# A change to a kernel

A Trainium2 kernel in raw Bass. Each change is traced through the code before it is run; then its result is given, and at the end why.

## The inputs

The reference program's inputs, by name, type and shape:

~~~text
x: float32 [32, 32, 512]
ctx_768: float32 [32, 257, 384]
mask_BxS_bk0: bool [32, 32]
L0_xattn_Wq: float32 [512, 512]
L0_xattn_Wkv: float32 [1024, 384]
L0_attn_Wq: float32 [512, 1024]
L0_attn_bq: float32 [1024]
L0_attn_Wk: float32 [512, 1024]
L0_attn_bk: float32 [1024]
L0_attn_Wv: float32 [512, 1024]
L0_attn_bv: float32 [1024]
L0_attn_Wb: float32 [512, 16]
L0_attn_bb: float32 [16]
L0_attn_Wfd: float32 [512, 16]
L0_attn_bfd: float32 [16]
L0_attn_fast_decay_bias: float32 [16]
L0_attn_Wsd: float32 [512, 16]
L0_attn_bsd: float32 [16]
L0_attn_slow_decay_bias: float32 [16]
L0_attn_Wfg: float32 [512, 16]
L0_attn_bfg: float32 [16]
L0_attn_Wsg: float32 [512, 16]
L0_attn_bsg: float32 [16]
L0_attn_Wg: float32 [512, 1024]
L0_attn_bg: float32 [1024]
L0_attn_onorm_w: float32 [64]
L0_attn_Wo: float32 [1024, 512]
L0_attn_bo: float32 [512]
L0_attn_resonance_flux: float32 []
L0_ffn_router_w: float32 [512, 8]
L0_ffn_gate_proj: float32 [8, 512, 1408]
L0_ffn_up_proj: float32 [8, 512, 1408]
L0_ffn_down_proj: float32 [8, 1408, 512]
~~~

## The kernel

This version passes the check below. Parts that the changes do not touch are left out, as marked.

~~~python
from contextlib import ExitStack, contextmanager
import concourse.bass as bass
from concourse import mybir
F32 = mybir.dt.float32
F32R = mybir.dt.float32r
U8 = mybir.dt.uint8
I32 = mybir.dt.int32
ALU = mybir.AluOpType
ACT = mybir.ActivationFunctionType
AX = mybir.AxisListType
P = 128
B, N, C = 32, 32, 512
TOK = B * N
NT = TOK // P
BT = P // N
KC = C // P
M, CY = 257, 384
KY = CY // P
HX, DX = 16, 32
HG = P // DX
H, DK = 16, 64
HC = H * DK // P
HALF = TOK // 2
TH = HALF // P
SG = B * H // P
BS = P // H
W = 8
NZ = 10
QT = BS * N
# ... lines 30 to 32 left out
E, F = 8, 1408
FC = F // P
BLK = 256
RING = 4
NB = -(-F // BLK)
TILES = (2 * TOK + E * (P - 1)) // P
NG = 5
# ... lines 40 to 43 left out
    def sem(name):
        made.append(nc.alloc_semaphore(name))
        return made[-1]
# ... lines 47 to 49 left out
class Chain:
    def __init__(self, eng, sem):
        self.eng, self.sem, self.n, self.base = eng, sem, 0, 0
    def link(self, ins):
        self.n += 1
        ins.then_inc(self.sem, 1)
        self.eng.wait_ge(self.sem, self.base + self.n)
def layer_norm(nc, tag, x_nat, xnT, ident, psum, row_scale=None, residual_T=None, before=None, after=None, xn=None):
    with ExitStack() as ctx:
        sb = lambda name, shape: ctx.enter_context(nc.sbuf_tensor(tag + name, shape, F32))
        sem = lambda name: ctx.enter_context(nc.semaphore(tag + name))
        stats, mv = sb("stats", [P, NT, 6]), sb("mv", [P, NT, 2])
        var, std, rs = sb("var", [P, NT]), sb("std", [P, NT]), sb("rs", [P, NT])
        xn = xn if xn is not None else sb("xn", [P, NT, C])
        own, added, res_ready, var_ready, std_ready = sem("own"), sem("added"), sem("res"), sem("varr"), sem("stdr")
        xn_ready, tr_done, copied = sem("xnr"), sem("tr"), sem("cp")
        b = before or {}
        with nc.Block() as block:
            @block.sync
            def _(sp):
                if "sync" in b:
                    b["sync"](sp)
            @block.gpsimd
            def _(pool):
                if "gpsimd" in b:
                    b["gpsimd"](pool)
            @block.vector
            def _(dve):
# ... lines 78 to 95 left out
                for t in range(NT):
                    nc.vector.tensor_scalar(xn[:, t, :], x_nat[:, t, :], mv[:, t, 0:1], rs[:, t:t + 1],
                                            ALU.subtract, ALU.mult).then_inc(xn_ready, 1)
            @block.scalar
            def _(act):
                act.wait_ge(var_ready, 1)
                nc.scalar.activation(std[:, :], var[:, :], ACT.Sqrt).then_inc(std_ready, 1)
                for t in range(NT):
                    act.wait_ge(tr_done, t + 1)
                    nc.scalar.copy(xnT[:, :, t * P:(t + 1) * P],
                                   psum[t % 2].rearrange("p (k n) -> p k n", k=KC)).then_inc(copied, 1)
            @block.tensor
            def _(pe):
                if "tensor" in b:
                    b["tensor"](pe)
                if residual_T is not None:
                    for t in range(NT):
                        if t >= 2:
                            pe.wait_ge(added, t - 1)
                        for k in range(KC):
                            mm = pe.transpose(psum[2 + t % 2][:, k * P:(k + 1) * P],
                                              residual_T[:, k, t * P:(t + 1) * P], ident[:, :])
                        mm.then_inc(res_ready, 1)
                for t in range(NT):
                    pe.wait_ge(xn_ready, t + 1)
                    if t >= 2:
                        pe.wait_ge(copied, t - 1)
                    for k in range(KC):
                        mm = pe.transpose(psum[t % 2][:, k * P:(k + 1) * P], xn[:, t, k * P:(k + 1) * P], ident[:, :])
                    mm.then_inc(tr_done, 1)
                if after is not None:
                    pe.wait_ge(copied, NT)
                    after(pe)
def cross_attention(nc, d, ps, ident, x_nat, xnT, mask_scale):
    with ExitStack() as ctx:
        sb = lambda name, shape: ctx.enter_context(nc.sbuf_tensor(name, shape, F32))
        sem = lambda name: ctx.enter_context(nc.semaphore(name))
        wq = sb("xa_wq", [P, KC, C])
        wkv = sb("xa_wkv", [P, KY, 2 * C])
        ctx_last = sb("ctx_last", [P, KY, B])
        v_last = sb("v_last", [B, C])
# ... lines 137 to 154 stand in the diff
            pool.wait_ge(consts, 1)
            nc.gpsimd.affine_select(out=ident[:, :], in_=ident[:, :], compare_op=ALU.not_equal, fill=1.0, base=0,
                                    pattern=[[-1, P]], channel_multiplier=1).then_inc(consts, 1)
            nc.gpsimd.memset(block_mask[:, :, :], 0.0).then_inc(consts, 1)
            pool.wait_ge(consts, 3)
            for h in range(HG):
                nc.gpsimd.memset(block_mask[h * DX:(h + 1) * DX, h, :], 1.0).then_inc(consts, 1)
        def mask_rows(dve, ch):
# ... lines 163 to 182 stand in the diff
                        pe.wait_ge(q_copied, i - 3)
                    for k in range(KC):
# ... lines 185 to 277 stand in the diff
                        mm.then_inc(t_done, 1)
                def apply(b, s, tail, r4):
                    pe.wait_ge(t_copied, (b + 1) * 3)
# ... lines 281 to 325 stand in the diff
                    if not (isinstance(b, int) and b < 2):
                        dve.wait_ge(s_done, (b - 1) * KC)
                    q = qT[:, :, bass.ds(b * N, N)]
                    nc.vector.tensor_tensor(q_blocks[s][:, :, :, :], q[:, :, None, :].to_broadcast([P, KC, HG, N]),
                                            block_mask[:, None, :, :].to_broadcast([P, KC, HG, N]),
                                            ALU.mult).then_inc(qb_done, 1)
                def maxima(b, s):
                    for c in range(KC):
                        dve.wait_ge(s_done, b * KC + c + 1)
                        nc.vector.tensor_reduce(neg_max[s][:, c:c + 1], ps[c][:, 0:M], AX.X, ALU.max,
                                                negate=True).then_inc(max_done, 1)
                def normalize(b, s):
                    dve.wait_ge(exp_done, (b + 1) * KC)
                    nc.vector.reciprocal(total[s][:, :], total[s][:, :]).then_inc(recip_done, 1)
                    dve.wait_ge(recip_done, b + 1)
# ... lines 341 to 350 stand in the diff
                                            block_mask[:, None, :, :].to_broadcast([P, KC, HG, N]),
                                            ALU.mult).then_inc(masked_done, 1)
                    dve.wait_ge(masked_done, b + 1)
# ... lines 354 to 371 stand in the diff
    with ExitStack() as ctx:
        sb = lambda name, shape: ctx.enter_context(nc.sbuf_tensor(name, shape, F32))
        sem = lambda name: ctx.enter_context(nc.semaphore(name))
        w = [sb(f"pw{n}", [P, KC, H * DK]) for n in "kqv"]
        bias = sb("p_bias", [P, 3, HC])
        w_gates = sb("w_gates", [P, KC, NG * H])
        g_bias, g_bias2 = sb("g_bias", [NG * H, 1]), sb("g_bias2", [NG * H, 1])
        head_cols = sb("head_cols", [P, HC, H])
        kqT = sb("kqT", [P, HC, 2, QT])
        vT = sb("vT", [P, HC, QT])
        q_sq = [sb(f"q_sq{s}", [P, QT]) for s in range(2)]
        gates, qq = sb("gates", [NG * H, QT]), sb("qq", [H, QT])
        gram = [sb(f"gram{s}", [P, HC, 2, 3, N]) for s in range(2)]
        v_row = [sb(f"v_row{s}", [P, H * DK]) for s in range(2)]
        bk, prod = sb("r_bk", [P, N, N]), sb("r_solve", [P, 2 * N * N // 4])
        rkq, inv = sb("r_rkq", [P, 2, N]), sb("r_inv", [P, 2, N])
        bk2, rho, kap, tmp = sb("r_bk2", [P, N]), sb("r_rho", [P, N]), sb("r_kap", [P, N]), sb("r_tmp", [P, N])
        cf, mix = sb("r_cf", [P, N, NZ]), sb("r_mix", [P, 3, NZ])
        half_low = sb("r_half_low", [P, W, W])
        w_in = [sem(f"pw_in{n}") for n in "kqvg"]
        zeroed, consts, bias_done = sem("g_zeroed"), sem("p_consts"), sem("g_bias_done")
        pj_done, pj_used, sq_done, qq_mm, qq_used = sem("pj_done"), sem("pj_used"), sem("sq_done"), sem("qq_mm"), sem("qq_used")
# ... lines 394 to 399 left out
        PJ_BANK = [0, 1, 7]
        SPLIT = 22
        def bc(ap, shape):
            return ap.to_broadcast([P] + shape)
        with nc.Block() as block:
            @block.sync
            def _(sp):
                sp.dma_start(w[0][:, :, :], d["Wk"].rearrange("(k p) n -> p k n", p=P)).then_inc(w_in[0], 16)
                for n, name in enumerate(("bk", "bq", "bv")):
                    sp.dma_start(bias[:, n, :], d[name]).then_inc(w_in[0], 16)
                sp.dma_start(w[1][:, :, :], d["Wq"].rearrange("(k p) n -> p k n", p=P)).then_inc(w_in[1], 16)
                for g, name in enumerate(("b", "fd", "sd", "fg", "sg")):
                    sp.dma_start(w_gates[:, :, g * H:(g + 1) * H],
                                 d["W" + name].rearrange("(k p) h -> p k h", p=P)).then_inc(w_in[3], 16)
                    sp.dma_start(g_bias[g * H:(g + 1) * H, :], d["b" + name]).then_inc(w_in[3], 16)
                sp.wait_ge(zeroed, 1)
                sp.dma_start(g_bias2[H:2 * H, :], d["fast_decay_bias"]).then_inc(w_in[3], 16)
                sp.dma_start(g_bias2[2 * H:3 * H, :], d["slow_decay_bias"]).then_inc(w_in[3], 16)
                sp.dma_start(w[2][:, :, :], d["Wv"].rearrange("(k p) n -> p k n", p=P)).then_inc(w_in[2], 16)
                sp.dma_start(rf[:, :], d["rf"].to_broadcast([P, 1])).then_inc(rf_in, 16)
                for q in range(SG):
# ... lines 421 to 428 left out
                    cols = slice(q * QT, (q + 1) * QT)
                    sp.wait_ge(pj_used, (q + 1) * JOBS)
                    sp.wait_ge(qq_used, q + 1)
                    sp.dma_start(d["gates"][0:NG * H, cols], gates[:, :]).then_inc(gates_out, 16)
                    sp.dma_start(d["gates"][NG * H:(NG + 1) * H, cols], qq[:, :]).then_inc(gates_out, 16)
# ... lines 434 to 436 left out
                    for i in range(BS):
                        b = q * BS + i
                        rows = slice(i * H, (i + 1) * H)
                        sp.dma_start(G[rows, q, :, :, :].rearrange("h i e n -> h i (e n)"),
                                     d["gram"][b * N:(b + 1) * N, :].rearrange("i (h e) -> h i e", h=H)).then_inc(loaded[q], 16)
                        sp.dma_start(gt[rows, q, :, :],
# ... lines 443 to 446 left out
            def _(pool):
                nc.gpsimd.memset(g_bias2[:, :], 0.0).then_inc(zeroed, 1)
                nc.gpsimd.memset(head_cols[:, :, :], 0.0).then_inc(consts, 1)
                pool.wait_ge(consts, 1)
                for c in range(HC):
                    for a in range(2):
                        nc.gpsimd.memset(head_cols[a * DK:(a + 1) * DK, c, 2 * c + a:2 * c + a + 1], 1.0).then_inc(consts, 1)
                pool.wait_ge(consts, 1 + 2 * HC)
                nc.gpsimd.memset(half_low[:, :, :], 0.0).then_inc(masked, 1)
                pool.wait_ge(masked, 1)
                for x in range(W):
                    if x:
                        nc.gpsimd.memset(half_low[:, x, 0:x], 1.0).then_inc(masked, 1)
                    nc.gpsimd.memset(half_low[:, x, x:x + 1], 0.5).then_inc(masked, 1)
# ... lines 461 to 463 left out
            def _(pe):
                def sum_squares(q, c):
                    if q == 0 and c == 0:
                        pe.wait_ge(consts, 1 + 2 * HC)
# ... lines 468 to 472 left out
                for q in range(SG):
                    cols = slice(q * QT, (q + 1) * QT)
                    n = q * JOBS
                    for part in (0, 1, 3, 2):
                        if q == 0:
                            pe.wait_ge(w_in[part], [64, 16, 16, 16 * (2 * NG + 2)][part])
                        for c in range(HC if part < 3 else 1):
                            if n >= 3:
                                pe.wait_ge(pj_used, n - 2)
                            for k in range(KC):
                                if part < 3:
                                    mm = pe.matmul(ps[PJ_BANK[n % 3]][:, 0:QT], w[part][:, k, c * P:(c + 1) * P], xnT[:, k, cols],
                                                   start=(k == 0), stop=(k == KC - 1))
                                else:
                                    mm = pe.matmul(ps[PJ_BANK[n % 3]][0:NG * H, 0:QT], w_gates[:, k, :], xnT[:, k, cols],
                                                   start=(k == 0), stop=(k == KC - 1))
                            mm.then_inc(pj_done, 1)
# ... lines 490 to 496 left out
                    for t in (2 * q, 2 * q + 1):
                        tc = tile_cols(t)
                        for j in range(PAIRS):
# ... lines 500 to 503 left out
                            bank = [ps[2 + 2 * (m % 2)], ps[3 + 2 * (m % 2)]]
                            if j < 4:
                                for i in range(2):
                                    for a in range(2):
                                        rows = slice(a * DK, (a + 1) * DK)
                                        mm = pe.matmul(bank[a][:, i * 2 * P:(i + 1) * 2 * P], kqT[rows, 2 * j + i, 0, tc],
                                                       kqT[rows, 2 * j + i, :, tc], start=True, stop=True)
                            elif j < 6:
                                for i in range(4):
                                    for a in range(2):
                                        rows, c = slice(a * DK, (a + 1) * DK), (j - 4) * 4 + i
                                        mm = pe.matmul(bank[a][:, i * P:(i + 1) * P], vT[rows, c, tc], vT[rows, c, tc],
                                                       start=True, stop=True)
                            else:
                                for c in range(HC):
                                    mm = pe.transpose(bank[c // 4][:, (c % 4) * P:(c % 4 + 1) * P], vT[:, c, tc], ident[:, :])
                            mm.then_inc(pair_done, 1)
            def take_pair(eng, copy, a, t, j):
                m = t * PAIRS + j
                eng.wait_ge(pair_done, m + 1)
                bank = ps[2 + 2 * (m % 2) + a]
                used = pair_dve if a == 0 else pair_act
                if j == 0 and t >= 2:
                    eng.wait_ge(gram_out[t % 2], 16 * (t // 2))
                if j == 6:
                    if t >= 2:
                        eng.wait_ge(v_out[t % 2], 16 * (t // 2))
                    copy(v_row[t % 2][:, a * 512:(a + 1) * 512], bank).then_inc(used, 1)
                    return
                for b in range(BT):
                    rows = slice(b * N, (b + 1) * N)
                    if j < 4:
                        dst = gram[t % 2][rows, 2 * j:2 * j + 2, a, 0:2, :]
                        src = bank.rearrange("p (i e b n) -> p i e b n", i=2, e=2, b=BT)[rows, :, :, b, :]
                    else:
                        dst = gram[t % 2][rows, (j - 4) * 4:(j - 3) * 4, a, 2, :]
                        src = bank.rearrange("p (i b n) -> p i b n", i=4, b=BT)[rows, :, b, :]
                    ins = copy(dst, src)
                ins.then_inc(used, 1)
            @block.scalar
            def _(act):
# ... lines 545 to 547 left out
                for q in range(SG):
# ... lines 549 to 551 left out
                    for part in (0, 1, 3, 2):
                        if part == 3 and q:
                            roots(q - 1)
                        for c in range(HC if part < 3 else 1):
# ... lines 556 to 562 left out
                            else:
                                dst = vT[:, c, :] if part == 2 else kqT[:, c, part, :]
                                nc.scalar.activation(dst, ps[PJ_BANK[n % 3]][:, 0:QT], ACT.Silu,
# ... lines 566 to 572 left out
                    for t in (2 * q, 2 * q + 1):
                        for j in range(PAIRS):
                            take_pair(act, nc.scalar.copy, 1, t, j)
                roots(SG - 1)
            @block.vector
            def _(dve):
# ... lines 579 to 607 left out
                def prepare(g):
# ... lines 609 to 618 left out
                    link(tt(tmp[:, :], beta, kap[:, :], ALU.subtract))
# ... lines 620 to 635 left out
                def solve(g, steps):
                    for i in steps:
                        parts, at = [], 0
                        for e, lo in ((1, i), (0, i + 1)):
                            size = i * (N - lo)
                            if size:
                                parts.append((e, lo, prod[:, at:at + size].rearrange("p (j t) -> p j t", j=i)))
                            at += size
                        for e, lo, part in parts:
                            ins = tt(part, bc(bk[:, i, 0:i][:, :, None], [i, N - lo]), bc(G[:, g, i, e, lo:N][:, None, :], [i, N - lo]), ALU.mult)
                        link(ins)
                        for e, lo, part in parts:
                            ins = tt(G[:, g, 0:i, e, lo:N], G[:, g, 0:i, e, lo:N], part, ALU.subtract)
                        link(ins)
                first, rest = range(N - 1, SPLIT, -1), range(SPLIT, 0, -1)
                dve.wait_ge(w_in[3], 16 * (2 * NG + 2))
                tt(g_bias[:, :], g_bias[:, :], g_bias2[:, :], ALU.add).then_inc(bias_done, 1)
                mixing()
                for q in range(SG):
# ... lines 655 to 658 left out
                    if q:
                        prepare(q - 1)
                        solve(q - 1, first)
# ... lines 662 to 672 left out
def recurrence(nc, d, ps, xnT, G, gt, phi, wz, rf, gate):
    with ExitStack() as ctx:
        sb = lambda name, shape: ctx.enter_context(nc.sbuf_tensor(name, shape, F32))
        sem = lambda name: ctx.enter_context(nc.semaphore(name))
# ... lines 677 to 679 left out
        blank = outw[:, 0, 0:C // N, :].rearrange("p j t -> p (j t)")
# ... lines 681 to 696 left out
        with nc.Block() as block:
            @block.sync
            def _(sp):
                sp.dma_start(wg[:, :, :], d["Wg"].rearrange("(k p) n -> p k n", p=P)).then_inc(g_in, 16)
                for c in range(HC):
                    sp.dma_start(bg[:, c, :], d["bg"].rearrange("p c -> c p")[c:c + 1, :],
                                 allow_slow_non_contiguous=True).then_inc(g_in, 16)
                sp.wait_ge(zeroed, 4)
                sp.dma_start(d["x_slots"].rearrange("(s p) c -> p s c", p=P),
                             blank[:, None, :].to_broadcast([P, TILES, C])).then_inc(blank_out, 16)
                sp.wait_ge(blank_out, 16)
                sp.wait_ge(out_done, N * POOL_STEPS)
                for s in range(SG):
                    sp.dma_start(d["outw"][s * P:(s + 1) * P, :], outw[:, s, :, :].rearrange("p j t -> p (j t)")).then_inc(stored, 16)
                sp.wait_ge(stored, 16 * SG)
            @block.gpsimd
            def _(pool):
                nc.gpsimd.memset(z[:, 0:NZ - 1, :], 0.0).then_inc(zeroed, 1)
                nc.gpsimd.memset(z[:, NZ - 1:NZ, :], 1.0).then_inc(zeroed, 1)
                nc.gpsimd.memset(ones[:, :], 1.0).then_inc(zeroed, 1)
                nc.gpsimd.memset(outw[:, :, :, :], 0.0).then_inc(zeroed, 1)
                pool.wait_ge(zeroed, 4)
                pool.wait_ge(blank_out, 16)
                for t in range(N):
                    u, m, n = t % PSI, t + 1, t * POOL_STEPS
                    pool.wait_ge(psi_ready, t + 1)
                    nc.gpsimd.tensor_tensor(cg[:, :, :], cap[u][:, :, :], gt[:, :, 3:5, t].rearrange("p s e -> p e s"),
                                            ALU.mult).then_inc(out_done, 1)
                    pool.wait_ge(out_done, n + 1)
                    nc.gpsimd.tensor_tensor(outs[:, :, :, 0:m], psi[u][:, :, :, 0:m], bc(cg[:, :, :, None], [2, SG, m]),
                                            ALU.mult).then_inc(out_done, 1)
                    pool.wait_ge(out_done, n + 2)
                    nc.gpsimd.tensor_tensor(outsum[:, :, 0:m], outs[:, 0, :, 0:m], outs[:, 1, :, 0:m], ALU.add).then_inc(out_done, 1)
                    pool.wait_ge(out_done, n + 3)
                    nc.gpsimd.tensor_tensor(outw[:, :, 0:m, t], outsum[:, :, 0:m], G[:, :, 0:m, 1, t], ALU.mult).then_inc(out_done, 1)
            @block.tensor
            def _(pe):
                pe.wait_ge(g_in, 16 * (HC + 1))
                pe.wait_ge(zeroed, 3)
                for n in range(2 * NT):
                    t, hf = n // 2, n % 2
                    if n >= 8:
                        pe.wait_ge(g_used, n - 7)
                    for k in range(KC):
                        pe.matmul(ps[n % 8], xnT[:, k, t * P:(t + 1) * P], wg[:, k, hf * 512:(hf + 1) * 512], start=(k == 0), stop=False)
                    pe.matmul(ps[n % 8], ones[:, :], bg[:, hf * 4:(hf + 1) * 4, :].rearrange("o c p -> o (c p)"),
                              start=False, stop=True).then_inc(g_done, 1)
            @block.scalar
            def _(act):
                for t in range(N):
                    act.wait_ge(nm_ready, t + 1)
                    nc.scalar.activation(root[:, :, :], nm[:, :, :], ACT.Sqrt).then_inc(root_ready, 1)
                    n = t - LATE
                    if 0 <= n < 2 * NT:
                        act.wait_ge(g_done, n + 1)
                        nc.scalar.copy(gate[:, n // 2, (n % 2) * 8:(n % 2 + 1) * 8, :].rearrange("p h k -> p (h k)"), ps[n % 8]).then_inc(g_used, 1)
                act.wait_ge(g_used, 2 * NT)
                for t in range(NT):
                    rows = gate[:, t, :, :].rearrange("p h k -> p (h k)")
                    nc.scalar.activation(rows, rows, ACT.Silu)
            @block.vector
            def _(dve):
# ... lines 759 to 763 left out
                for t in range(N):
                    u, m = t % PSI, t + 1
                    if t:
                        link(tt(pr[:, :, :, 0:t], phi[:, :, :, 0:t], bc(G[:, None, :, 0:t, 0, t], [2, SG, t]), ALU.mult))
                        rows = [(x, min(x + W, m), min(x + W, t)) for x in range(0, m, W)]
                        parts, at = [], 0
# ... lines 770 to 804 left out
def outputs(nc, d, ps, ident, x_nat, gate):
    with ExitStack() as ctx:
        sb = lambda name, shape: ctx.enter_context(nc.sbuf_tensor(name, shape, F32))
        sem = lambda name: ctx.enter_context(nc.semaphore(name))
# ... lines 809 to 812 left out
        oT = [sb(f"o_gT{s}", [P, HC, P]) for s in range(2)]
        ss, rms, inv = sb("o_ss", [P, H]), sb("o_rms", [P, H]), [sb(f"o_inv{s}", [P, H]) for s in range(2)]
        w_in, t_in = sem("ow_in"), [sem(f"ot_in{s}") for s in range(2)]
        consts, blocks_zero, x_bias = sem("o_consts"), sem("blocks_zero"), sem("x_bias")
# ... lines 817 to 820 left out
        O_BANK, T_BANK, Y_BANK = 0, 4, 6
        with nc.Block() as block:
            @block.sync
            def _(sp):
                sp.wait_ge(blocks_zero, 2)
                for t in range(NT):
                    s = t % 2
                    if t >= 2:
                        sp.wait_ge(o_done, t - 1)
                    for i in range(BT):
                        b = t * BT + i
                        sp.dma_start(outw[s][i * N:(i + 1) * N, :, i * N:(i + 1) * N],
                                     d["outw"][b * H:(b + 1) * H, :].rearrange("h (j t) -> j h t", j=N)).then_inc(t_in[s], 16)
                    sp.dma_start(v_row[s][:, :, :].rearrange("p h k -> p (h k)"), d["v_rows"][t * P:(t + 1) * P, :]).then_inc(t_in[s], 16)
                    if t == 0:
                        sp.dma_start(wo[:, :, :], d["Wo"].rearrange("(c p) n -> p c n", p=P)).then_inc(w_in, 16)
                        for a in range(2):
                            sp.dma_start(w_norm[a * DK:(a + 1) * DK, :], d["onorm_w"]).then_inc(w_in, 16)
                        sp.dma_start(bo[:, :], d["bo"].to_broadcast([P, C])).then_inc(w_in, 16)
            @block.gpsimd
            def _(pool):
                nc.gpsimd.memset(eps[:, :], EPS).then_inc(consts, 1)
                for s in range(2):
                    nc.gpsimd.memset(outw[s][:, :, :], 0.0).then_inc(blocks_zero, 1)
            @block.tensor
            def _(pe):
                def mix(t):
# ... lines 848 to 852 left out
                    for h in range(H):
                        mm = pe.matmul(ps[O_BANK + 2 * s + h // 8][:, (h % 8) * DK:(h % 8 + 1) * DK], outw[s][:, h, :],
                                       v_row[s][:, h, :], start=True, stop=True)
                    mm.then_inc(o_done, 1)
                def project_out(t):
# ... lines 858 to 861 left out
                    for c in range(HC):
                        mm = pe.transpose(ps[T_BANK + c // 4][:, (c % 4) * P:(c % 4 + 1) * P],
# ... lines 864 to 870 left out
                    for c in range(HC):
                        if c % 4 == 0:
                            pe.wait_ge(oT_done, 2 * t + c // 4 + 1)
                        mm = pe.matmul(ps[Y_BANK + s], oT[s][:, c, :], wo[:, c, :], start=(c == 0), stop=(c == HC - 1))
# ... lines 875 to 939 left out
def delta_rule(nc, d, ps, ident, x_nat, xnT):
    with nc.sbuf_tensor("r_gram", [P, SG, N, 3, N], F32) as G, nc.sbuf_tensor("r_gates", [P, SG, NG + 1, N], F32) as gt, \
            nc.sbuf_tensor("r_phi", [P, 2, SG, N], F32) as phi, nc.sbuf_tensor("r_wz", [P, SG, N, 3, NZ], F32) as wz, \
            nc.sbuf_tensor("r_rf", [P, 1], F32) as rf:
        project(nc, d, ps, ident, xnT, G, gt, phi, wz, rf)
        with nc.sbuf_tensor("o_gate", [P, NT, H, DK], F32) as gate:
# ... lines 946 to 950 left out
def route(nc, d, ps, xnT, xn3, weight, slot, slot_w, tile_expert):
    with ExitStack() as ctx:
        sb = lambda name, shape: ctx.enter_context(nc.sbuf_tensor(name, shape, F32))
        sem = lambda name: ctx.enter_context(nc.semaphore(name))
# ... lines 955 to 958 left out
        s, best, at_best, first = sb("s", [P, NT, E]), sb("best", [P, NT]), sb("at_best", [P, NT, E]), sb("first", [P, NT])
# ... lines 960 to 965 left out
        slot_f, seen, which = sb("slot_f", [P, 2, NT]), sb("seen", [P, TILES, E - 1]), sb("which", [P, TILES])
        changed = sb("changed", [P, TILES])
        w_in, consts, scored, own, shifted, exp_done = sem("rt_in"), sem("rt_consts"), sem("scored"), sem("rt_own"), sem("shifted"), sem("rt_exp")
# ... lines 969 to 973 left out
            def _(sp):
                sp.dma_start(router[:, :, :], d["router_w"].rearrange("(k p) e -> p k e", p=P)).then_inc(w_in, 16)
# ... lines 976 to 999 left out
            def _(pe):
                pe.wait_ge(w_in, 16)
                for t in range(NT):
                    for k in range(KC):
                        mm = pe.matmul(ps[0][:, t * E:(t + 1) * E], xnT[:, k, t * P:(t + 1) * P], router[:, k, :],
                                       start=(k == 0), stop=(k == KC - 1))
                mm.then_inc(scored, 1)
                pe.wait_ge(counted, 1)
                pe.matmul(ps[1][:, 0:NT * E], before_m[:, :], chosen[:, :, :].rearrange("p t e -> p (t e)"), start=True, stop=False)
                pe.matmul(ps[1][:, 0:NT * E], ones_m[:, :], earlier[:, :, :].rearrange("p t e -> p (t e)"), start=False, stop=True)
                pe.matmul(ps[2][:, 0:E], ones_m[:, :], count[:, :], start=True, stop=True).then_inc(ranked, 1)
            @block.scalar
            def _(act):
                act.wait_ge(shifted, 1)
                nc.scalar.activation(e[:, :, :], e[:, :, :], ACT.Exp).then_inc(exp_done, 1)
# ... lines 1015 to 1064 left out
def experts(nc, d, ps, ident, x_nat, slot, slot_w, tile_expert, out):
    with ExitStack() as ctx:
        sb = lambda name, shape, dt=F32: ctx.enter_context(nc.sbuf_tensor(name, shape, dt))
        sem = lambda name: ctx.enter_context(nc.semaphore(name))
# ... lines 1069 to 1084 left out
        GU_BANK, H_BANK, X_BANK, Y_BANK = 0, 3, 5, 6
# ... lines 1086 to 1223 left out
            def _(pool):
                pool.wait_ge(gl_done, STEPS)
                pool.wait_ge(y_out[0], 16 * ((TILES + 1) // 2))
                pool.wait_ge(y_out[1], 16 * (TILES // 2))
                for t in range(NT):
                    for r in range(2):
                        nc.gpsimd.indirect_dma_start(
                            out=yg[r][t][:, :], out_offset=None, in_=d["y_slots"],
                            in_offset=bass.IndirectOffsetOnAxis(ap=slot[:, r * NT + t:r * NT + t + 1], axis=0)).then_inc(y_in[t], 16)
# ... lines 1233 to 1269 left out
def perceiver_layer(nc, d, out):
    with ExitStack() as ctx:
        sb = lambda name, shape, dt=F32: ctx.enter_context(nc.sbuf_tensor(name, shape, dt))
        ps = [ctx.enter_context(nc.psum_tensor(f"bank{i}", [P, 512], F32))[:, :] for i in range(8)]
        ident = sb("ident", [P, P])
# ... lines 1275 to 1277 left out
        slot = sb("slot", [P, 2 * NT], I32)
        slot_w = sb("slot_w", [P, 2, NT])
        tile_expert = sb("tile_expert", [P, 2, TILES], I32)
        with nc.sbuf_tensor("xnT", [P, KC, TOK], F32) as xnT:
            cross_attention(nc, d, ps, ident, x_nat, xnT, mask_scale)
            delta_rule(nc, d, ps, ident, x_nat, xnT)
            with nc.sbuf_tensor("xn3", [P, NT, C], F32) as xn3:
# ... lines 1285 to 1314 left out
    for name, shape in SCRATCH.items():
# ... lines 1316 to 1320 left out
~~~

## The check

Each version is built for the chip and then run in the instruction-level simulator with its race detector on. The run must end, and the outputs must be finite and agree with the reference within bounds. A version can fail by a data race, a semaphore race, a deadlock, NaN or inf, wrong values, a read of memory that it has not written, or a refusal by the build. The simulator fills memory that was never written with NaN and refuses most reads of bytes that still belong to an earlier tile.

## Change 1, to the kernel above

~~~diff
--- before.py
+++ after.py
@@ -137,18 +137,26 @@
         block_mask = sb("block_mask", [P, HG, N])
         qT = sb("qT", [P, KC, TOK])
         oT = sb("oT", [P, KC, TOK])
+        k_last = sb("k_last", [P, KC, B])
+        raw = sb("ctx_raw", [P, 2, KY, M])
+        sbr = lambda name, shape: ctx.enter_context(nc.sbuf_tensor(name, shape, F32R))
+        wkv_hi, wkv_lo = sbr("xa_wkv_hi", [P, KY, 2 * C]), sbr("xa_wkv_lo", [P, KY, 2 * C])
+        ctx_hi, ctx_lo = ([sbr(f"ctx_{n}{s}", [P, KY, 2, M - 1]) for s in range(2)] for n in ("hi", "lo"))
         mask_u8 = ctx.enter_context(nc.sbuf_tensor("mask_u8", [P, NT], U8))
         x_in, w_in, consts, vl_done, vl_copied, vl_out = (sem("x_in"), sem("xw_in"), sem("consts"), sem("vl_done"),
                                                           sem("vl_copied"), sem("vl_out"))
+        wq_in, kl_copied, ctx_in, hi_done, lo_done, wkv_split = sem("xq_in"), sem("kl_copied"), sem("ctx_in"), sem("ctx_hi_done"), sem("ctx_lo_done"), sem("wkv_split")
+        def load_context(sp, j):
+            for a in range(2):
+                sp.dma_start(raw[:, a, :, :], d["ctxT"][2 * j + a:2 * j + a + 1, :, :].rearrange("a (k p) m -> p (a k) m", p=P)
+                             ).then_inc(ctx_in, 16)
         def load(sp):
             sp.dma_start(x_nat[:, :, :], d["x"].rearrange("(t p) c -> p t c", p=P)).then_inc(x_in, 16)
             sp.dma_start(mask_u8[:, :], d["mask"]).then_inc(x_in, 16)
+            sp.dma_start(wq[:, :, :], d["wqT"].rearrange("(k p) n -> p k n", p=P)).then_inc(wq_in, 16)
             sp.dma_start(wkv[:, :, :], d["wkvT"].rearrange("(k p) n -> p k n", p=P)).then_inc(w_in, 16)
             sp.dma_start(ctx_last[:, :, :], d["ctx_last"].rearrange("(k p) n -> p k n", p=P)).then_inc(w_in, 16)
-            sp.dma_start(wq[:, :, :], d["wqT"].rearrange("(k p) n -> p k n", p=P)).then_inc(w_in, 16)
-            sp.wait_ge(w_in, 48)
-            sp.wait_ge(vl_copied, 1)
-            sp.dma_start(d["v_last"], v_last[:, :]).then_inc(vl_out, 16)
+            load_context(sp, 0)
         def constants(pool):
             ones = nc.gpsimd.memset(ident[:, :], 0.0)
             ones.then_inc(consts, 1)
@@ -163,20 +171,31 @@
             dve.wait_ge(x_in, 32)
             ch.link(nc.vector.tensor_copy(mask_scale[:, :], mask_u8[:, :]))
             ch.link(nc.vector.tensor_scalar(mask_scale[:, :], mask_scale[:, :], DX ** -0.5, None, ALU.mult))
-            dve.wait_ge(vl_done, 1)
-            nc.vector.tensor_copy(v_last[:, :], ps[7][0:B, :]).then_inc(vl_copied, 1)
-        def last_values(pe):
-            pe.wait_ge(w_in, 48)
-            pe.wait_ge(consts, 2)
-            for k in range(KY):
-                mm = pe.matmul(ps[7][0:B, :], ctx_last[:, k, :], wkv[:, k, C:2 * C], start=(k == 0), stop=(k == KY - 1))
-            mm.then_inc(vl_done, 1)
         layer_norm(nc, "n1_", x_nat, xnT, ident, ps, row_scale=mask_scale[:, :],
-                   before={"sync": load, "gpsimd": constants, "vector": mask_rows, "tensor": last_values})
+                   before={"sync": load, "gpsimd": constants, "vector": mask_rows,
+                           "tensor": lambda pe: pe.wait_ge(consts, 2)})
+        def split_hi(act, s):
+            nc.scalar.copy(ctx_hi[s][:, :, :, :], raw[:, :, :, 0:M - 1].rearrange("p a k m -> p k a m")).then_inc(hi_done, 1)
+        def split_lo(s):
+            nc.vector.tensor_tensor(ctx_lo[s][:, :, :, :], raw[:, :, :, 0:M - 1].rearrange("p a k m -> p k a m"),
+                                    ctx_hi[s][:, :, :, :].bitcast(F32), ALU.subtract).then_inc(lo_done, 1)
         q_done, q_copied = sem("q_done"), sem("q_copied")
         with nc.Block() as block:
+            @block.sync
+            def _(sp):
+                sp.wait_ge(vl_copied, 1)
+                sp.dma_start(d["v_last"], v_last[:, :]).then_inc(vl_out, 16)
+            @block.scalar
+            def _(act):
+                act.wait_ge(w_in, 32)
+                nc.scalar.copy(wkv_hi[:, :, :], wkv[:, :, :]).then_inc(wkv_split, 1)
+                act.wait_ge(ctx_in, 32)
+                split_hi(act, 0)
+                act.wait_ge(vl_done, 2)
+                nc.scalar.copy(k_last[:, :, :].rearrange("p c b -> p (c b)"), ps[6][:, 0:KC * B]).then_inc(kl_copied, 1)
             @block.tensor
             def _(pe):
+                pe.wait_ge(wq_in, 16)
                 for i in range(2 * KC):
                     c, hf = i % KC, i // KC
                     if i >= 4:
@@ -185,93 +204,109 @@
                         mm = pe.matmul(ps[i % 4], wq[:, k, c * P:(c + 1) * P], xnT[:, k, hf * HALF:(hf + 1) * HALF],
                                        start=(k == 0), stop=(k == KC - 1))
                     mm.then_inc(q_done, 1)
+                pe.wait_ge(w_in, 32)
+                for k in range(KY):
+                    mm = pe.matmul(ps[7][0:B, :], ctx_last[:, k, :], wkv[:, k, C:2 * C], start=(k == 0), stop=(k == KY - 1))
+                mm.then_inc(vl_done, 1)
+                for c in range(KC):
+                    for k in range(KY):
+                        mm = pe.matmul(ps[6][:, c * B:(c + 1) * B], wkv[:, k, c * P:(c + 1) * P], ctx_last[:, k, :],
+                                       start=(k == 0), stop=(k == KY - 1))
+                mm.then_inc(vl_done, 1)
             @block.vector
             def _(dve):
                 for i in range(2 * KC):
                     c, hf = i % KC, i // KC
                     dve.wait_ge(q_done, i + 1)
                     nc.vector.tensor_copy(qT[:, c, hf * HALF:(hf + 1) * HALF], ps[i % 4]).then_inc(q_copied, 1)
-        attend(nc, d, ps, ident, wkv, block_mask, qT, oT, vl_out)
+                    if i == KC:
+                        dve.wait_ge(wkv_split, 1)
+                        nc.vector.tensor_tensor(wkv_lo[:, :, :], wkv[:, :, :], wkv_hi[:, :, :].bitcast(F32), ALU.subtract).then_inc(wkv_split, 1)
+                        dve.wait_ge(hi_done, 1)
+                        split_lo(0)
+                dve.wait_ge(vl_done, 1)
+                nc.vector.tensor_copy(v_last[:, :], ps[7][0:B, :]).then_inc(vl_copied, 1)
+        attend(nc, d, ps, ident, wkv_hi, wkv_lo, k_last, ctx_hi, ctx_lo, block_mask, qT, oT, vl_out,
+               load_context, split_hi, split_lo, ctx_in, hi_done, lo_done)
         layer_norm(nc, "n2_", x_nat, xnT, ident, ps, residual_T=oT)
-def attend(nc, d, ps, ident, wkv, block_mask, qT, oT, vl_out):
+def attend(nc, d, ps, ident, wkv_hi, wkv_lo, k_last, ctx_hi, ctx_lo, block_mask, qT, oT, vl_out,
+           load_context, split_hi, split_lo, ctx_in, hi_done, lo_done):
     with ExitStack() as ctx:
         sb = lambda name, shape: ctx.enter_context(nc.sbuf_tensor(name, shape, F32))
         sem = ctx.enter_context(cleared_semaphores(nc))
-        ctxT = [sb(f"ctxT{s}", [P, KY, M]) for s in range(2)]
-        kT = [sb(f"xkT{s}", [P, KC, M]) for s in range(2)]
+        kT = sb("xkT", [P, 2, KC, M])
         val = [sb(f"xv{s}", [P, 2, C]) for s in range(2)]
-        v_tail = [sb(f"v_tail{s}", [1, C]) for s in range(4)]
+        v_tail = [sb(f"v_tail{s}", [KC, P]) for s in range(4)]
         q_blocks = [sb(f"q_blocks{s}", [P, KC, HG, N]) for s in range(2)]
         prob = [sb(f"prob{s}", [P, KC, M]) for s in range(2)]
         probT = [sb(f"probT{s}", [P, 2, C]) for s in range(2)]
-        probT_tail = [sb(f"probT_tail{s}", [1, C]) for s in range(2)]
+        probT_tail = [sb(f"probT_tail{s}", [KC, KC, P]) for s in range(2)]
         neg_max = [sb(f"neg_max{s}", [P, KC]) for s in range(2)]
         total = [sb(f"total{s}", [P, KC]) for s in range(2)]
         o_masked = sb("o_masked", [P, KC, HG, N])
-        ctx_in, tail_in = [sem(f"ctx_in{s}") for s in range(2)], [sem(f"tail_in{s}") for s in range(4)]
+        tail_in = [sem(f"tail_in{s}") for s in range(4)]
         k_done, k_copied, v_done, v_copied = sem("k_done"), sem("k_copied"), sem("v_done"), sem("v_copied")
         s_done, max_done, exp_done, norm_done = sem("s_done"), sem("max_done"), sem("exp_done"), sem("norm_done")
         t_done, t_copied, o_done, o_taken, qb_done = sem("t_done"), sem("t_copied"), sem("o_done"), sem("o_taken"), sem("qb_done")
         recip_done, masked_done = sem("recip_done"), sem("masked_done")
-        def batches(eng, step):
-            step(0, 0, 0)
-            with eng.Fori(0, B // 2 - 1) as i:
-                step(i * 2 + 1, 1, i)
-                step(i * 2 + 2, 0, i + 1)
-            step(B - 1, 1, B // 2 - 1)
         first = lambda b: isinstance(b, int) and b == 0
         with nc.Block() as block:
             @block.sync
             def _(sp):
-                def load_context(b):
-                    if b >= 2:
-                        sp.wait_ge(k_done, (b - 1) * KC)
-                        sp.wait_ge(v_done, (b - 1) * 2)
-                    sp.dma_start(ctxT[b % 2][:, :, :], d["ctxT"][b:b + 1, :, :].rearrange("a (k p) m -> p (a k) m", p=P)
-                                 ).then_inc(ctx_in[b % 2], 16)
                 def load_tail(b):
                     if b >= 4:
                         sp.wait_ge(o_done, b - 3)
-                    sp.dma_start(v_tail[b % 4][:, :], d["v_last"][b:b + 1, :]).then_inc(tail_in[b % 4], 16)
-                load_context(0)
-                load_context(1)
+                    sp.dma_start(v_tail[b % 4][:, :], d["v_last"][b:b + 1, :].rearrange("a (c n) -> (a c) n", c=KC)
+                                 ).then_inc(tail_in[b % 4], 16)
                 sp.wait_ge(vl_out, 16)
-                load_tail(0)
-                load_tail(1)
-                for b in range(2, B):
-                    load_context(b)
-                    load_tail(b)
+                for j in range(B // 2):
+                    if j:
+                        sp.wait_ge(lo_done, j)
+                        load_context(sp, j)
+                    load_tail(2 * j)
+                    load_tail(2 * j + 1)
             @block.tensor
             def _(pe):
-                def keys_values(b, s, r):
-                    pe.wait_ge(ctx_in[s], (r + 1) * 16)
+                def three(bank, parts, others):
+                    hi, lo = parts
+                    other_hi, other_lo = others
+                    for k in range(KY):
+                        pe.matmul(bank, hi(k), other_hi(k), start=(k == 0), stop=False)
+                        pe.matmul(bank, hi(k), other_lo(k), start=False, stop=False)
+                        mm = pe.matmul(bank, lo(k), other_hi(k), start=False, stop=(k == KY - 1))
+                    return mm
+                def keys(j, s):
+                    pe.wait_ge(lo_done, j + 1)
                     for c in range(KC):
-                        if not first(b):
-                            pe.wait_ge(exp_done, (b - 1) * KC + c + 1)
-                        for k in range(KY):
-                            mm = pe.matmul(ps[c][:, 0:M], wkv[:, k, c * P:(c + 1) * P], ctxT[s][:, k, :],
-                                           start=(k == 0), stop=(k == KY - 1))
-                        mm.then_inc(k_done, 1)
+                        if not first(j):
+                            pe.wait_ge(exp_done, (j * 2 - 1) * KC + c + 1)
+                        three(ps[c],
+                              [lambda k, w=w: w[:, k, c * P:(c + 1) * P] for w in (wkv_hi, wkv_lo)],
+                              [lambda k, x=x: x[s][:, k, :, :].rearrange("p a m -> p (a m)") for x in (ctx_hi, ctx_lo)]
+                              ).then_inc(k_done, 1)
+                def values(b, j, s):
+                    pe.wait_ge(lo_done, j + 1)
                     if not (isinstance(b, int) and b < 2):
                         pe.wait_ge(t_copied, (b - 1) * 3)
                     for m in range(2):
-                        for k in range(KY):
-                            mm = pe.matmul(ps[4 + m], ctxT[s][:, k, m * P:(m + 1) * P], wkv[:, k, C:2 * C],
-                                           start=(k == 0), stop=(k == KY - 1))
-                        mm.then_inc(v_done, 1)
-                def scores(b, s):
+                        three(ps[4 + m],
+                              [lambda k, x=x: x[s[0]][:, k, s[1], m * P:(m + 1) * P] for x in (ctx_hi, ctx_lo)],
+                              [lambda k, w=w: w[:, k, C:2 * C] for w in (wkv_hi, wkv_lo)]).then_inc(v_done, 1)
+                def scores(b, s, j):
                     pe.wait_ge(qb_done, b + 1)
                     for c in range(KC):
-                        pe.wait_ge(k_copied, b * KC + c + 1)
-                        pe.matmul(ps[c][:, 0:M], q_blocks[s][:, c, :, :].rearrange("p h n -> p (h n)"), kT[s][:, c, :],
+                        pe.wait_ge(k_copied, j * (KC + 1) + c + 2)
+                        pe.matmul(ps[c][:, 0:M], q_blocks[s][:, c, :, :].rearrange("p h n -> p (h n)"), kT[:, s, c, :],
                                   start=True, stop=True).then_inc(s_done, 1)
                 def turn(b, s, values_ahead):
                     pe.wait_ge(norm_done, b + 1)
                     for m in range(3):
                         if m > 0 and values_ahead:
                             pe.wait_ge(v_copied, (b + 1) * 2 + m)
-                        rows = P if m < 2 else 1
-                        bank = [6, 4, 5][m]
+                        if m == 2:
+                            pe.transpose(ps[5][0:KC, 0:P], prob[s][:, :, M - 1], ident[:, :]).then_inc(t_done, 1)
+                            break
+                        rows, bank = P, [6, 4][m]
                         for c in range(KC):
                             mm = pe.transpose(ps[bank][0:rows, c * P:(c + 1) * P], prob[s][:, c, m * P:m * P + rows],
                                               ident[:, :])
@@ -281,45 +316,73 @@
                     pe.wait_ge(tail_in[tail], (r4 + 1) * 16)
                     if not first(b):
                         pe.wait_ge(o_taken, b)
+                    pe.matmul(ps[7], v_tail[tail][:, :], probT_tail[s][:, :, :].rearrange("e c n -> e (c n)"), start=True, stop=False)
                     for c in range(KC):
                         cols = slice(c * P, (c + 1) * P)
                         for m in range(2):
-                            pe.matmul(ps[7][:, cols], val[s][:, m, cols], probT[s][:, m, cols], start=(m == 0), stop=False)
-                        mm = pe.matmul(ps[7][:, cols], v_tail[tail][:, cols], probT_tail[s][:, cols], start=False, stop=True)
+                            mm = pe.matmul(ps[7][:, cols], val[s][:, m, cols], probT[s][:, m, cols], start=False,
+                                           stop=(c == KC - 1 and m == 1))
                     mm.then_inc(o_done, 1)
-                def ahead(b, s, r, tail, r4):
-                    keys_values(b + 1, 1 - s, r)
-                    turn(b, s, True)
-                    scores(b + 1, 1 - s)
-                    apply(b, s, tail, r4)
-                keys_values(0, 0, 0)
-                scores(0, 0)
-                ahead(0, 0, 0, 0, 0)
-                ahead(1, 1, 1, 1, 0)
-                ahead(2, 0, 1, 2, 0)
+                def first_ahead(b, j, slot, tail, r4):
+                    values(b + 1, j, (slot, 1))
+                    turn(b, 0, True)
+                    scores(b + 1, 1, j)
+                    apply(b, 0, tail, r4)
+                def second_ahead(b, j, slot, tail, r4):
+                    values(b + 1, j + 1, (1 - slot, 0))
+                    keys(j + 1, 1 - slot)
+                    turn(b, 1, True)
+                    scores(b + 1, 0, j + 1)
+                    apply(b, 1, tail, r4)
+                values(0, 0, (0, 0))
+                keys(0, 0)
+                scores(0, 0, 0)
+                first_ahead(0, 0, 0, 0, 0)
+                second_ahead(1, 0, 0, 1, 0)
                 with pe.Fori(0, B // 4 - 1) as i:
-                    ahead(i * 4 + 3, 1, i * 2 + 2, 3, i)
-                    ahead(i * 4 + 4, 0, i * 2 + 2, 0, i + 1)
-                    ahead(i * 4 + 5, 1, i * 2 + 3, 1, i + 1)
-                    ahead(i * 4 + 6, 0, i * 2 + 3, 2, i + 1)
+                    first_ahead(i * 4 + 2, i * 2 + 1, 1, 2, i)
+                    second_ahead(i * 4 + 3, i * 2 + 1, 1, 3, i)
+                    first_ahead(i * 4 + 4, i * 2 + 2, 0, 0, i + 1)
+                    second_ahead(i * 4 + 5, i * 2 + 2, 0, 1, i + 1)
+                first_ahead(B - 2, B // 2 - 1, 1, 2, B // 4 - 1)
                 turn(B - 1, 1, False)
                 apply(B - 1, 1, 3, B // 4 - 1)
             @block.scalar
             def _(act):
-                def step(b, s, r):
-                    for c in range(KC):
-                        act.wait_ge(k_done, b * KC + c + 1)
-                        nc.scalar.copy(kT[s][:, c, :], ps[c][:, 0:M]).then_inc(k_copied, 1)
+                def take_values(b, s):
                     if not (isinstance(b, int) and b < 2):
                         act.wait_ge(o_done, b - 1)
                     for m in range(2):
                         act.wait_ge(v_done, b * 2 + m + 1)
                         nc.scalar.copy(val[s][:, m, :], ps[4 + m]).then_inc(v_copied, 1)
+                def take_keys(j):
+                    if not first(j):
+                        act.wait_ge(s_done, j * 2 * KC)
+                    nc.scalar.copy(kT[:, :, :, M - 1], k_last[:, :, bass.ds(j * 2, 2)].rearrange("p c a -> p a c")).then_inc(k_copied, 1)
+                    for c in range(KC):
+                        act.wait_ge(k_done, j * KC + c + 1)
+                        nc.scalar.copy(kT[:, :, c, 0:M - 1], ps[c].rearrange("p (a m) -> p a m", a=2)).then_inc(k_copied, 1)
+                def exponents(b, s):
                     for c in range(KC):
                         act.wait_ge(max_done, b * KC + c + 1)
                         nc.scalar.activation(prob[s][:, c, :], ps[c][:, 0:M], ACT.Exp, bias=neg_max[s][:, c:c + 1],
                                              accum_out=total[s][:, c:c + 1]).then_inc(exp_done, 1)
-                batches(act, step)
+                def pair(j, slot, last=False):
+                    take_values(j * 2, 0)
+                    take_keys(j)
+                    exponents(j * 2, 0)
+                    if not last:
+                        act.wait_ge(ctx_in, (j + 2) * 32)
+                        if not first(j):
+                            act.wait_ge(v_done, j * 4)
+                        split_hi(act, 1 - slot)
+                    take_values(j * 2 + 1, 1)
+                    exponents(j * 2 + 1, 1)
+                pair(0, 0)
+                with act.Fori(0, B // 4 - 1) as i:
+                    pair(i * 2 + 1, 1)
+                    pair(i * 2 + 2, 0)
+                pair(B // 2 - 1, 1, last=True)
             @block.vector
             def _(dve):
                 def spread_queries(b, s):
@@ -341,10 +404,12 @@
                     nc.vector.tensor_tensor(prob[s][:, :, :], prob[s][:, :, :],
                                             total[s][:, :, None].to_broadcast([P, KC, M]), ALU.mult).then_inc(norm_done, 1)
                 def take_turned(b, s):
-                    for m in range(3):
+                    for m in range(2):
                         dve.wait_ge(t_done, b * 3 + m + 1)
-                        dst = probT[s][:, m, :] if m < 2 else probT_tail[s][:, :]
-                        nc.vector.tensor_copy(dst, ps[[6, 4, 5][m]][0:P if m < 2 else 1, :]).then_inc(t_copied, 1)
+                        nc.vector.tensor_copy(probT[s][:, m, :], ps[[6, 4][m]]).then_inc(t_copied, 1)
+                    dve.wait_ge(t_done, b * 3 + 3)
+                    nc.vector.tensor_tensor(probT_tail[s][:, :, :], ps[5][0:KC, 0:P][:, None, :].to_broadcast([KC, KC, P]),
+                                            ident[0:KC, 0:KC][:, :, None].to_broadcast([KC, KC, P]), ALU.mult).then_inc(t_copied, 1)
                 def take_out(b, s):
                     dve.wait_ge(o_done, b + 1)
                     nc.vector.tensor_tensor(o_masked[:, :, :, :], ps[7].rearrange("p (c h n) -> p c h n", c=KC, h=HG),
@@ -354,18 +419,27 @@
                     nc.vector.tensor_reduce(oT[:, :, bass.ds(b * N, N)], o_masked[:, :, :, :].rearrange("p c h n -> p c n h"),
                                             AX.X, ALU.add).then_inc(o_taken, 1)
                 def ahead(b, s):
-                    spread_queries(b + 1, 1 - s)
                     take_turned(b, s)
                     maxima(b + 1, 1 - s)
                     take_out(b, s)
                     normalize(b + 1, 1 - s)
+                def pair_ahead(j, slot, last=False):
+                    spread_queries(j * 2 + 1, 1)
+                    if not last:
+                        dve.wait_ge(hi_done, j + 2)
+                        split_lo(1 - slot)
+                    ahead(j * 2, 0)
+                    if not last:
+                        spread_queries(j * 2 + 2, 0)
+                        ahead(j * 2 + 1, 1)
                 spread_queries(0, 0)
                 maxima(0, 0)
                 normalize(0, 0)
-                ahead(0, 0)
-                with dve.Fori(0, B // 2 - 1) as i:
-                    ahead(i * 2 + 1, 1)
-                    ahead(i * 2 + 2, 0)
+                pair_ahead(0, 0)
+                with dve.Fori(0, B // 4 - 1) as i:
+                    pair_ahead(i * 2 + 1, 1)
+                    pair_ahead(i * 2 + 2, 0)
+                pair_ahead(B // 2 - 1, 1, last=True)
                 take_turned(B - 1, 1)
                 take_out(B - 1, 1)
 def project(nc, d, ps, ident, xnT, G, gt, phi, wz, rf):
~~~

### Trace

1. Hunks in order.
- Hunk 1 adds `k_last`, `raw`, `wkv_hi/lo`, `ctx_hi/lo` (F32R) and semaphores `wq_in`, `kl_copied`, `ctx_in`, `hi_done`, `lo_done`, `wkv_split`. The load adds context pair 0 and drops its w_in and vl_copied waits.
- Hunk 2 moves the last values (bank 7) out of the norm and adds the split helpers plus sync and scalar bodies in the query block.
- Hunk 3 adds the last keys (bank 6), `wkv_lo` and the first split.
- In attend, `kT` is one tensor for a batch pair, `v_tail` is [4,128], `probT_tail` is [4,4,128], and keys run per pair.
- The act and DVE loops now step by pairs.

2. Space per partition. Long-lived: x_nat, xnT, qT, oT are 64 KiB, wq 8, wkv 12, wkv_hi/lo 24, ctx_hi/lo 4 x 6144 B = 24, raw 6168 B, v_last 2, small ones about 2. That is near 142 KiB. Attend adds kT 8, val 8, prob 8, probT 8, q_blocks 4, tails 2+4, o_masked 2, about 44. The sum near 186 KiB is well below the roughly 208 KiB the Trainium skill gives on its SBUF page. During the norm, a 16 KiB `xn` replaces attend's part.

3. Removed waits. Who now guards wq and wkv? PE has `pe.wait_ge(wq_in, 16)` (one DMA) and `pe.wait_ge(w_in, 32)` (two DMAs), and act waits w_in 32 before `wkv_hi`. DVE reads wkv after `wkv_split` 1, which act gives after its w_in wait. DVE's own increment to 2 comes after its only wait, so that wait has one source. Ident for the norm keeps consts 2.

4. Query block. Can it lock? Act needs w_in 32 and ctx_in 32, both from DMAs already issued. DVE's added waits at i=4 are for act only; PE at i>=4 waits `q_copied`; act waits vl_done 2 only after both items DVE needs. Sync waits vl_copied from DVE's tail. There is no cycle. Banks 0..3, 6 and 7 are separate, and bank 6 is read after vl_done 2.

5. `kl_copied` has no waiter. Is k_last read early? Act reads it in attend's `take_keys(0)`, beyond the end of the Block. In the passing kernel the norm's last copies into `xnT` are read by the query matmuls with no wait on them, so Block ends order engine work in this kernel. In addition `split_lo(0)` follows wkv_lo on DVE, and PE waits lo_done 1.

6. Operand shapes. raw viewed as `p k a m` is [128,3,2,256], three free dims, matching ctx_hi. The keys' moving operand `p (a m)` is 512 contiguous, one bank. F32R meets F32R in every `three` matmul; hi parts are subtracted through `bitcast(F32)`. Start is set only on k=0's first matmul, followed by 8 accumulations. Values: stationary [128,128], moving 512. All are legal. hi*hi+hi*lo+lo*hi drops only lo*lo.

7. Raw is one buffer. Sync at j=1 waits lo_done 1, meaning split_lo(0) is finished, which followed hi_done 1. Then ctx_in goes 32 to 64; act in pair 0 waits `(0+2)*32`=64. At j=7 sync waits lo_done 7, reaching 256, and act in pair 6 waits 256. At j=15: lo_done 15, reaching 512, and pair 14 waits 512; pair 15 is `last`. No later load can fill an earlier count, since it follows lo_done.

8. Context slots. Pair j=1 (slot 1) overwrites ctx_hi[0] after `v_done` 4. values(1) is the fourth v_done and was issued after keys(0); matmuls complete in order by the TensorE page, so both readers are finished. DVE's split_lo waits hi_done 3, which is later. Pair 0 writes slot 1, not yet used.

9. PE start: values(0) banks 4,5; keys(0) banks 0..3; scores(0) waits `j*5+c+2` = 2..5. take_keys gives one increment for the last column, then c+2, so counts agree. values(1) has no t_copied wait: does it overwrite banks 4,5 before act reads them? Act does take_values(0) before take_keys(0), so scores(0)'s k_copied wait on the same queue already ordered both copies. That closes the most suspicious gap.

10. first_ahead(0): turn waits norm_done 1, hence exp_done 4, freeing banks 0..3 for scores(1). v_copied 3 needs act past split_hi, ctx_in 64, lo_done 1: all reachable. second_ahead(1): values(2) waits lo_done 2 and t_copied 3; keys(1) waits exp_done 5..8. DVE reaches maxima(1) after split_lo of pair 1, whose hi_done 2 act gives before take_values(1). Then scores(2) waits k_copied 7..10; take_keys(1) waits s_done 8 and produces 6..10.

11. Middle trip, i=0: first_ahead(2, j=1). Act pair 1 does values(2) with o_done 1, keys, exponents(2), which need maxima(2) in DVE pair_ahead(0). Then hi_done 3, DVE split_lo, take_turned(2). Sync tails 2,3 have no wait; tails 4,5 wait o_done 1,2, from apply(0),(1), which need nothing of context 3. No cycle. take_values(4) waits o_done 3 from apply(2), issued before values(4).

12. Last trips: PE Fori i=6 ends at second_ahead(29,14,0,...), then first_ahead(30,15,1,2,7) and turn/apply(31,tail 3,7). Scores(31) waits 15*5+c+2, total 80 = 16*5. DVE and act run pairs 1..14 in the loop and 15 after. Turn(31) reuses banks 6,4,5 after apply(30) waited t_copied 93. q_blocks: spread(31) waits s_done 120 = scores through 29.

13. Tail. The transpose of prob[:, :, 256] gives [4,128] in bank 5 after v_copied (b+1)*2+2. probT_tail[e,c,n] = tail[e,n]*ident[e,c], so v_tail.T @ it gives column block c the product with v_last[c*128+p]. It covers all 512 columns with start=True, so written bits are set for the whole bank and the eight later matmuls accumulate. Stop is on the last only; the PSUM page says last_mm has no observable effect. probT_tail reuse follows take_out(b-2)'s o_done wait.

14. kT last column: bank 6 is (c, b); k_last[:, :, 2j:2j+2] rearranged to `p a c` matches kT[:, :, :, M-1]. Key halves a=0,1 go to kT[:, a, c, 0:256]. All 257 columns are written before scores. Copying waits on s_done 8j, so no score still reads kT.

15. Weighing: no fault was found. The riskiest new access is values(1) into banks 4,5, closed by `pe.wait_ge(k_copied, j * (KC + 1) + c + 2)` in scores(0) with act's order take_values then take_keys. Remaining doubt lies in unseen builder checks on F32R and the partial stop. The forecast is a pass.

Verdict before the run: it passes the check (chance of passing: 83 in 100).

### Result

The version passed the check. It also gave the right result on a Trainium2 chip.

## Why change 1 passed

A near version failed with a semaphore race:

~~~text
SemaphoreRace: Activation (I-208) increments semaphore 104:vl_copied from 1 to 2 and is not ordered after SP (I-200)'s wait for it >= 1, which can be met by DVE (I-287) (incremented it to 1) and also by this update: on hardware the wait may pass after either.
~~~

From that version to this one:

~~~diff
--- before.py
+++ after.py
@@ -146,5 +146,5 @@
         x_in, w_in, consts, vl_done, vl_copied, vl_out = (sem("x_in"), sem("xw_in"), sem("consts"), sem("vl_done"),
                                                           sem("vl_copied"), sem("vl_out"))
-        wq_in, ctx_in, hi_done, lo_done, wkv_split = sem("xq_in"), sem("ctx_in"), sem("ctx_hi_done"), sem("ctx_lo_done"), sem("wkv_split")
+        wq_in, kl_copied, ctx_in, hi_done, lo_done, wkv_split = sem("xq_in"), sem("kl_copied"), sem("ctx_in"), sem("ctx_hi_done"), sem("ctx_lo_done"), sem("wkv_split")
         def load_context(sp, j):
             for a in range(2):
@@ -193,5 +193,5 @@
                 split_hi(act, 0)
                 act.wait_ge(vl_done, 2)
-                nc.scalar.copy(k_last[:, :, :].rearrange("p c b -> p (c b)"), ps[6][:, 0:KC * B]).then_inc(vl_copied, 1)
+                nc.scalar.copy(k_last[:, :, :].rearrange("p c b -> p (c b)"), ps[6][:, 0:KC * B]).then_inc(kl_copied, 1)
             @block.tensor
             def _(pe):
~~~

The fragile place is the store of `v_last` from sync: `sp.wait_ge(vl_copied, 1)` and then `sp.dma_start(d["v_last"], v_last[:, :])`. In the query block two engines copy last rows out of PSUM. DVE copies bank 7 into `v_last` after `vl_done` 1 and increments `vl_copied`. Activation copies bank 6 into `k_last` after `vl_done` 2. No wait orders these two copies against each other.

In the near version the `k_last` copy also incremented `vl_copied`. The message names that increment (I-208, from 1 to 2) and the DVE increment (I-287), either of which can meet SP's wait for >= 1 (I-200). By the code, had Activation finished first, sync could have stored `v_last` before DVE wrote it; that order on a chip is not run.

Here the copy ends in `.then_inc(kl_copied, 1)`, so in the printed lines `vl_copied` has one increment, DVE's, and the wait has one meaning. `kl_copied` has no waiter, and no other wait can be met by it. `k_last` is first read in `take_keys(0)`, on the same engine and in the later Block. The rule, that a wait must not be meetable by different unordered increments, is read from the message; the check only lists a semaphore race among the failures.

The trace in hindsight. Step 4 carries the deciding fact, "Sync waits vl_copied from DVE's tail", but tests it only for a cycle. The single-source test was applied to `wkv_split` in step 3 and not to `vl_copied`, where the near version broke. Step 5 sees that `kl_copied` has no waiter without saying what the separate name prevents.

Step 5's claim that Block ends order engine work is an inference from other sections, partly left out; the pass agrees with it. The pass also settles step 15's doubts: the builder accepts the F32R operands and the partial `stop`, and the chip gave the right result. The recounted values (512 for `ctx_in`, 80 for `k_copied`, 93 for `t_copied`, 120 for `s_done`) hold.

To carry over. When a change moves one producer into a block and adds a second on another engine, list every increment of each semaphore that has a low-threshold wait. If two unordered increments can meet it, the wait does not show which copy finished.
